# A change to a kernel

A Trainium2 kernel in raw Bass for eight cores. Each change is traced through the code before it is run; then its result is given, and at the end why.

## The inputs

From the reference program:

~~~python
kernel_name = 'mk_macaron_d1_jaxref_1024_81fb5f'
~~~

The reference program's inputs, by name, type and shape, before any split over the cores:

~~~text
L0_attn_u: float32 [8, 2048, 1024]
L0_attn_W_in: float32 [1024, 4384]
L0_attn_conv_w: float32 [2304, 4]
L0_attn_conv_b: float32 [2304]
L0_attn_dt_bias: float32 [32]
L0_attn_A_log: float32 [32]
L0_attn_norm_w: float32 [2048]
L0_attn_norm_b: float32 [2048]
L0_attn_W_out: float32 [2048, 1024]
L0_ffn_qweights: int32 [6, 1024, 1024]
L0_ffn_scales: float32 [6, 1024, 64]
L0_ffn_biases: float32 [6, 1024]
L0_ffn_lora_a: float32 [6, 32, 1024]
L0_ffn_lora_b: float32 [6, 1024, 32]
L0_ffn_ln_gamma: float32 [3, 1024]
L0_ffn_ln_beta: float32 [3, 1024]
~~~

## The kernel

This version passes the check below. Parts that the changes do not touch are left out, as marked.

~~~python
import numpy as np
import ml_dtypes
import concourse.bass as bass
import concourse.mybir as mybir
from concourse.bass_utils import run_bass_kernel_spmd
from concourse.alu_op_type import AluOpType
from contextlib import ExitStack
F32 = mybir.dt.float32
BF16 = mybir.dt.bfloat16
I32 = mybir.dt.int32
AF = mybir.ActivationFunctionType
OP = AluOpType
T = 2048
D = 1024
DI = 2048
DPROJ = 4384
# ... lines 17 to 23 stand in the diff
        "lsqm", "mu", "m2", "lvar", "lln", "lr", "nmr", "ha", "hw", "x1", "xst0", "xst1",
        "xst2", "l1mm", "l2mm", "yev", "ysq", "ystat", "yln", "yr", "ynm", "g", "res",
        "phase", "mconst", "mprep", "alx", "winc", "wi0", "wi1", "wi2", "wi3", "wi4", "wo0",
        "wo1", "xo0", "xo1", "xo2", "ost0", "ost1", "ost2", "projmm", "evac", "halo", "csil",
# ... lines 28 to 34 stand in the diff
    nc = bass.Bass("TRN2", target_bir_lowering=False)
    st = ExitStack()
    def din(name, shape, dt=F32):
        return nc.dram_tensor(name, shape, dt, kind="ExternalInput").ap()
# ... lines 39 to 53 left out
    cbias = din("cbias", [128, 18])
    dtb = din("dtb", [128, 1])
    alog = din("alog", [128, 1])
    identb = din("identb", [128, 128], BF16)
    trimask = din("trimask", [128, 128], BF16)
    mneg = din("mneg", [128, 512], BF16)
    onesbf = din("onesbf", [128, 128], BF16)
    onesf = din("onesf", [128, 128])
    i96 = din("i96", [96, 64], BF16)
    eind = din("eind", [96, 32 * 128], BF16)
    qind = din("qind", [12, 512], BF16)
    out_t = nc.dram_tensor("out", [D, T], F32, kind="ExternalOutput").ap()
    wdq = nc.dram_tensor("wdq", [6, D, D], BF16, kind="Internal").ap()
# ... lines 67 to 70 left out
    s = {n: st.enter_context(nc.semaphore(n)) for n in SEMS}
    def sb(stk, name, shape, dt=F32):
        return stk.enter_context(nc.sbuf_tensor(name, shape, dt))
    hb = sb(st, "hb", [128, 8 * T], BF16)
    onesb_sb = sb(st, "onesb_sb", [128, 128], BF16)
    bc_sb = sb(st, "bc_sb", [128, 48])
    lnw_sb = sb(st, "lnw_sb", [128, 24])
# ... lines 78 to 101 stand in the diff
        bnm = sb(fst, "bnm", [128, 3])
        evm_sb = sb(fst, "evm_sb", [128, 1])
        lbs = sb(fst, "lbs", [128, 4])
        rs = sb(fst, "rs", [128, 2])
        nwc_sb = sb(fst, "nwc_sb", [128, 16])
# ... lines 107 to 119 left out
        return (la_sb if och % 2 == 0 else lb_sb)[:]
# ... lines 121 to 170 stand in the diff
            return [[] for _ in range(16)]
# ... lines 172 to 234 left out
    MIXORDER = mixer_order()
    UPOS = {u: i for i, u in enumerate(MIXORDER)}
    WORDER = [u for u in MIXORDER if u[0] in ("dt", "in", "z")]
    WPOS = {u: i for i, u in enumerate(WORDER)}
# ... lines 239 to 276 left out
    def hchunk(dc, t):
        return hb[:, dc * T + t * 512: dc * T + (t + 1) * 512]
    def ychunk(n, dc):
# ... lines 280 to 298 stand in the diff
            e.wait_ge(s["wb"], (0, 10, 16, 20, 48)[L])
        for dc in range(8):
            mm = e.matmul(out=bank(5), lhsT=onesb_sb[:], rhs=hchunk(dc, t),
                          start=dc == 0, stop=dc == 7)
        mm.then_inc(s["lsum"], 1)
        for dc in range(8):
            if dc % 4 == 0:
                e.wait_ge(s["xsq"], 2 * L + 1 + dc // 4)
            mm = e.matmul(out=bank(6), lhsT=onesb_sb[:], rhs=lsq[:, dc * 512:(dc + 1) * 512],
                          start=dc == 0, stop=dc == 7)
        mm.then_inc(s["lsqm"], 1)
    def pe_deq(e, k):
        w, dc = k // 8, k % 8
# ... lines 312 to 339 left out
        for dc in range(8):
# ... lines 341 to 363 left out
    def pe_linear(e, call, which, n):
# ... lines 365 to 375 left out
        for och in range(8):
# ... lines 377 to 379 left out
            for dc in range(8):
# ... lines 381 to 387 stand in the diff
            if which == 1 and call == 0 and n < 10 and och % 2 == 1:
# ... lines 389 to 404 left out
    def pe_ffn(e, call):
        if call == 0:
            e.wait_ge(s["c_small"], 16 * 8)
            e.wait_ge(s["bsp"], 4)
            for i in range(3):
# ... lines 410 to 423 stand in the diff
            return
# ... lines 425 to 427 left out
        elif kind == "in":
# ... lines 429 to 454 left out
        for dc in range(8):
# ... lines 456 to 503 left out
    def pe_xp(e, t, j):
# ... lines 505 to 507 left out
        src = xslot(t * 18 + 2 + j)
        for q in range(4):
            mm = e.transpose(out=ubank16(u)[:, q * 128:(q + 1) * 128],
                             in_=src[:, q * 128:(q + 1) * 128], identity=idb_sb[:])
        mm.then_inc(s["xpmm"], 1)
    def pe_decay(e, t, j):
        for h in (2 * j, 2 * j + 1):
            k = t * 32 + h
# ... lines 516 to 521 stand in the diff
            e.matmul(out=bank(4 + h % 2), lhsT=elhs[0:108, h * 128:(h + 1) * 128],
                     rhs=third(arhs, t)[0:108, :], start=False, stop=True).then_inc(s["emm"], 1)
    def pe_off(e, t, j):
# ... lines 525 to 527 left out
        if j == 0:
            e.wait_ge(s["sbc"], 16 * t + 16)
# ... lines 530 to 581 left out
    def pe_out(e, t, och):
# ... lines 583 to 585 left out
        for j in range(16):
# ... lines 587 to 589 left out
            if och == 0:
                e.wait_ge(s["yg"], t * 16 + j + 1)
            mm = e.matmul(out=ubank(u),
                          lhsT=wohalf(i)[:, j % 8 * 128:(j % 8 + 1) * 128],
                          rhs=yb[:, j * 512:(j + 1) * 512], start=j == 0, stop=j == 15)
            if j % 8 == 7:
# ... lines 596 to 607 stand in the diff
        pe_proj(e, ("dt", 1, 0))
# ... lines 609 to 615 left out
        for t in range(-1, 4):
# ... lines 617 to 647 left out
            if n < 4:
# ... lines 649 to 655 left out
                if n < 3:
# ... lines 657 to 667 stand in the diff
            e.tensor_copy(out=htile(L % 4, h),
                          in_=xhalf(j).rearrange("p (c t) -> p c t", c=4)).then_inc(s["xbc"], 1)
    def dve_ln_mid(e, L):
        e.wait_ge(s["lsum"], L + 1)
        e.tensor_scalar(out=mu_sb[:], in0=bank(5), scalar1=-1.0 / D, scalar2=None,
                        op0=OP.mult).then_inc(s["mu"], 1)
        e.wait_ge(s["lsqm"], L + 1)
        e.wait_ge(s["m2"], L + 1)
        e.scalar_tensor_tensor(out=v_sb[:], in0=bank(6), scalar=1.0 / D, in1=v_sb[:],
                               op0=OP.mult, op1=OP.subtract).then_inc(s["lvar"], 1)
    def dve_ln_scale(e, L, h):
        if h == 0:
            e.wait_ge(s["lr"], L + 1)
# ... lines 681 to 687 stand in the diff
    def dve_ln_shift(e, L, h):
        e.wait_ge(s["nmr"], L + 1)
        e.wait_ge(s["ha"], 2 * L + h + 1)
        a = e.tensor_tensor(out=htile(L % 4, h), in0=htile(L % 4, h),
                            in1=nmr_sb[:].unsqueeze(1).to_broadcast([128, 4, 512]), op=OP.add)
        if h == 1:
            a.then_inc(s["hw"], 1)
    def dve_ln_apply(e, L):
        for h in range(2):
            dve_ln_scale(e, L, h)
        for h in range(2):
            dve_ln_shift(e, L, h)
# ... lines 700 to 721 left out
    def dve_deq(e, k):
        w, dc = k // 8, k % 8
# ... lines 724 to 735 left out
        if even:
            e.tensor_scalar(out=nm[:], in0=rs[:, 0:1], scalar1=rs[:, 1:2], scalar2=-1.0 / D,
                            op0=OP.add, op1=OP.mult).then_inc(s["nm"], 1)
            e.wait_ge(s["nm"], (w // 2) * 8 + dc + 1)
        e.wait_ge(s["lomm"], k + 1)
        if w >= 4 and dc == 0:
            e.wait_ge(s["l1mm" if w == 4 else "l2mm"], 32)
            e.wait_ge(s["wdqst%d" % (w % 4)], 128)
# ... lines 744 to 755 stand in the diff
        e.wait_ge(s["wb"], 48)
        e.wait_ge(s["spl"], 30)
        e.tensor_copy(out=nwb.rearrange("p (j m) -> p j m", j=16),
                      in_=nwc_sb[:].unsqueeze(2).to_broadcast([128, 16, 128])
                      ).then_inc(s["nwp"], 1)
# ... lines 761 to 783 left out
    def dve_norm(e, N, h):
        e.wait_ge(s["yr"], N + 1)
        e.tensor_tensor(out=yhalf(N, h).rearrange("p (c t) -> p c t", c=4),
                        in0=yhalf(N, h).rearrange("p (c t) -> p c t", c=4),
                        in1=yr_sb[:].unsqueeze(1).to_broadcast([128, 4, 512]),
                        op=OP.mult).then_inc(s["ynm"], 1)
    def dve_res(e, call, n, och):
# ... lines 791 to 793 left out
        e.wait_ge(s["l2mm"], N * 8 + och + 1)
        e.scalar_tensor_tensor(out=hchunk(och, t), in0=bank(G % 3),
                               scalar=bc_sb[:, w * 8 + och:w * 8 + och + 1],
# ... lines 797 to 803 stand in the diff
                                   in0=htile(t, h), scalar=0.5,
                                   in1=xhalf(j).rearrange("p (c t) -> p c t", c=4),
                                   op0=OP.mult, op1=OP.add).then_inc(s["x1"], 1)
# ... lines 807 to 819 stand in the diff
        e.tensor_copy(out=bsp_sb[:, 0:48], in_=bc_sb[:]).then_inc(s["bsp"], 1)
        e.wait_ge(s["bsp"], 1)
        e.tensor_tensor(out=mu_sb[:, 0:48], in0=bc_sb[:], in1=bsp_sb[:, 0:48],
                        op=OP.subtract).then_inc(s["bsp"], 1)
        e.wait_ge(s["bsp"], 2)
        e.tensor_copy(out=bsp_sb[:, 48:96], in_=mu_sb[:, 0:48]).then_inc(s["bsp"], 1)
# ... lines 826 to 857 left out
    def dve_ffn(e, call):
        L0 = call * 8
# ... lines 860 to 872 stand in the diff
        for which, n in PHASES:
            N = call * 12 + n
# ... lines 875 to 886 stand in the diff
# ... lines 887 to 897 left out
                if call == 0 and n >= 10:
# ... lines 899 to 905 stand in the diff
                dve_ln_mid(e, n - 5)
            if n == 11:
                dve_hook(e, call, 2)
            for och in range(8):
# ... lines 910 to 920 left out
                if och == 4:
# ... lines 922 to 925 left out
                    if n < 2:
                        dve_ln_mid(e, L0 + 2 + n)
                    if call == 0 and n == 11:
# ... lines 929 to 940 stand in the diff
            e.wait_ge(s["adt"], t + 1)
            if t:
                e.wait_ge(s["expa"], t)
                e.wait_ge(s["spa"], 6 * t)
        e.tensor_tensor_scan(out=acum[:, q * 128:(q + 1) * 128], data0=onesf_sb[:],
                             data1=dta[:, q * 128:(q + 1) * 128], initial=0.0,
                             op0=OP.mult, op1=OP.add).then_inc(s["scan"], 1)
# ... lines 948 to 999 left out
    def dve_yo(e, t, j):
# ... lines 1001 to 1003 left out
        e.tensor_tensor(out=half(yos, k), in0=bank(7), in1=half(eas, k),
                        op=OP.mult).then_inc(s["yo"], 1)
    def dve_y(e, t, j):
        k = t * 16 + j
        e.wait_ge(s["ydmm"], k + 1)
        e.wait_ge(s["yo"], k + 1)
        e.tensor_tensor(out=half(yts, k), in0=bank(6), in1=half(yos, k),
                        op=OP.add).then_inc(s["ya"], 1)
        e.wait_ge(s["ya"], k + 1)
# ... lines 1013 to 1018 stand in the diff
        e.wait_ge(s["gsq"], t + 1)
        e.wait_ge(s["gm2"], t + 1)
        e.scalar_tensor_tensor(out=gvar[:], in0=ubank(("sq", t, 0)), scalar=1.0 / DI,
                               in1=gvar[:], op0=OP.mult, op1=OP.subtract).then_inc(s["gvar"], 1)
    def dve_sadd(e, t, q):
        for i in range(4):
            k = (t * 4 + q) * 4 + i
            e.wait_ge(s["stmm"], k + 1)
# ... lines 1027 to 1030 left out
    def dve_out(e, t, och):
        o = t * 8 + och
        x = xr[:, (o % 3) * 512:(o % 3) * 512 + 512]
        e.wait_ge(s["omm"], 2 * o + 2)
        e.wait_ge(s["xo%d" % (o % 3)], 16 * (o // 3 + 1))
        e.wait_ge(s["grr"], t + 1)
        e.tensor_tensor(out=ubank(("o", t, och)), in0=ubank(("o", t, och)), in1=grr[:],
                        op=OP.mult).then_inc(s["oscl"], 1)
        e.wait_ge(s["oscl"], o + 1)
        e.scalar_tensor_tensor(out=x, in0=ubank(("o", t, och)), scalar=bw_sb[:, och:och + 1],
                               in1=x, op0=OP.add, op1=OP.add).then_inc(s["oadd"], 1)
# ... lines 1042 to 1053 stand in the diff
        dve_silu(e, 0, 1)
        dve_tok(e, 0)
        dve_gmask(e, 0)
        for j in range(16):
            if j >= 1:
# ... lines 1059 to 1066 stand in the diff
            if t >= 0:
# ... lines 1068 to 1089 left out
            if n < 4:
                for kind, tt, i in loop2_units(t):
                    if kind == "st":
                        dve_sadd(e, n, i)
                    elif kind == "o":
                        dve_out(e, t, i)
# ... lines 1096 to 1108 stand in the diff
        e.wait_ge(s["mu"], L + 1)
        e.activation(out=v_sb[:], in_=mu_sb[:], func=AF.Square).then_inc(s["m2"], 1)
        e.wait_ge(s["lvar"], L + 1)
        e.activation(out=v_sb[:], in_=v_sb[:], func=AF.Ln, bias=eps_sb[:],
                     scale=1.0).then_inc(s["lln"], 1)
        e.wait_ge(s["lln"], L + 1)
        if L:
            e.wait_ge(s["hw"], L)
        e.activation(out=lr_sb[:], in_=v_sb[:], func=AF.Exp, scale=-0.5).then_inc(s["lr"], 1)
# ... lines 1118 to 1136 left out
        for dc in range(8):
# ... lines 1138 to 1148 left out
    def act_ffn(e, call):
        L0 = call * 8
        if call == 0:
            for dst, src in ((onesb_sb[:], onesbf), (sel_sb[:], seld), (bc_sb[:], biasc),
                             (lnw_sb[:], lnw3), (lnb_sb[:], lnb3), (evm_sb[:], evm),
                             (nwc_sb[:], nwc), (nbc_sb[:], nbc)):
                e.dma_start(out=dst, in_=src).then_inc(s["c_small"], 16)
            e.dma_start(out=la_f[:, 0:D], in_=lar[:, 0:D]).then_inc(s["c_la"], 16)
# ... lines 1157 to 1165 stand in the diff
                if n == 0:
                    act_ln_sq(e, L0 + 1)
# ... lines 1168 to 1183 left out
            if call == 0 and n in (9, 10):
                act_ln_r(e, n - 5)
            if call == 0 and n >= 9:
                act_wout(e, (2, 5, 7)[n - 9])
            if call == 0 and n == 10:
# ... lines 1189 to 1194 stand in the diff
                act_ln_sq(e, 6)
# ... lines 1196 to 1204 stand in the diff
        if U >= 3:
# ... lines 1206 to 1279 left out
    def act_gr(e, t):
        e.wait_ge(s["gvar"], t + 1)
        e.activation(out=gvar[:], in_=gvar[:], func=AF.Ln, bias=eps_sb[:], scale=1.0
                     ).then_inc(s["gln"], 1)
        e.wait_ge(s["gln"], t + 1)
        if t:
            e.wait_ge(s["oscl"], 8 * t)
        e.activation(out=grr[:], in_=gvar[:], func=AF.Exp, scale=-0.5).then_inc(s["grr"], 1)
    def act_sbc(e, t, q):
        for i in range(4):
            if t * 4 + q:
# ... lines 1291 to 1302 stand in the diff
        act_dt(e, 0)
        act_zsil(e, 0, 0)
# ... lines 1305 to 1310 stand in the diff
        act_dg(e, 0)
        act_bt(e, 0)
        act_dt_raw(e, 1)
# ... lines 1314 to 1322 stand in the diff
            n = t + 1
# ... lines 1324 to 1350 left out
                        act_zsil(e, n, j)
# ... lines 1352 to 1357 stand in the diff
                        act_zsil(e, n, i)
                    elif kind == "st" and i < 3:
# ... lines 1360 to 1362 left out
    def pool_wout(e, och):
        e.wait_ge(s["wocc"], och + 1)
# ... lines 1365 to 1393 stand in the diff
            e.wait_ge(s["winc"], 16 * 53)
# ... lines 1395 to 1414 left out
            e.tensor_copy(out=dsp[0:96, :], in_=dtr[0:96, :]).then_inc(s["sdp"], 1)
# ... lines 1416 to 1420 left out
            e.tensor_copy(out=dsp[32:64, :], in_=dtr[32:64, :]).then_inc(s["sdp"], 1)
            e.wait_ge(s["sdp"], 5 * t + 3)
            e.tensor_copy(out=dsp[64:96, :], in_=dtr[64:96, :]).then_inc(s["sdp"], 1)
# ... lines 1424 to 1476 left out
    def pool_sgm(e, t, q):
        for i in range(4):
            k = (4 * t + q) * 4 + i
            e.wait_ge(s["sbc"], k + 1)
            if k >= 4:
                e.wait_ge(s["sadd"], k - 3)
            d0 = (t % 2) * 256 + 128 + q * 32 + i * 8
            st = state[:, i * 512:(i + 1) * 512].rearrange("p (h v) -> p h v", h=8)
            e.tensor_tensor(out=st, in0=st,
                            in1=dgt[:, d0:d0 + 8].unsqueeze(2).to_broadcast([128, 8, 64]),
                            op=OP.mult).then_inc(s["sgm"], 1)
    def pool_xr(e, o):
# ... lines 1489 to 1500 stand in the diff
        o = t * 8 + och
        e.wait_ge(s["oadd"], o + 1)
# ... lines 1503 to 1516 stand in the diff
        for j in range(16):
# ... lines 1518 to 1544 left out
        for r in range(3):
            e.wait_ge(s["ost%d" % r], 16 * (11 if r < 2 else 10))
    def sp_x(e, call, j):
        i = j - (0, 16)[call]
        if j >= 3:
# ... lines 1550 to 1558 stand in the diff
                    in_=xdram(src, (i % 8) // 2, i % 2)).then_inc(s["xl%d" % (j % 3)], 16)
# ... lines 1560 to 1566 left out
        w, dc = k // 8, k % 8
# ... lines 1568 to 1571 left out
    def sp_w(e, w):
# ... lines 1573 to 1579 stand in the diff
            e.wait_ge(s["wb"], 48)
        if och >= 2:
            e.wait_ge(s["wocen"], och - 1)
            sp_wstore(e, och - 2)
        e.dma_start(out=wo_f(och), in_=woutp[och]).then_inc(s["wof%d" % (och % 2)], 16)
    def sp_wstore(e, och):
        e.wait_ge(s["wocen"], och + 1)
        e.dma_start(out=woutb[och], in_=wo_n(och)).then_inc(s["wost%d" % (och % 2)], 16)
    def sp_ffn(e, call):
        if call == 0:
            sp_scale(e, 0)
            sp_x(e, 0, 0)
            sp_x(e, 0, 1)
            for k in range(48):
# ... lines 1594 to 1612 stand in the diff
                            ("w", 6), ("w", 7), ("x", 15)):
                if kind == "w":
                    sp_wload(e, i)
                else:
# ... lines 1617 to 1630 stand in the diff
    def sp_wi(e, u):
# ... lines 1632 to 1637 stand in the diff
            U = u[1] * 18 + u[2]
            if U >= 3:
                e.wait_ge(s["cvmm"], U - 2)
            e.dma_start(out=dslot(U), in_=cdgb[u[2]]).then_inc(s["cdl%d" % (U % 3)], 16)
    def sp_wo(e, u):
        o = u[1] * 8 + u[2]
# ... lines 1644 to 1662 stand in the diff
    with nc.Block() as block:
# ... lines 1664 to 1672 stand in the diff
            dve_ffn(e, 0)
            stage_end(e, 1)
            dve_mixer(e)
            stage_end(e, 2)
# ... lines 1677 to 1700 left out
def host_inputs(inputs):
# ... lines 1702 to 1755 left out
    dtb = np.tile(dt_bias.reshape(32, 1), (4, 1))
    alog = np.tile(a_log.reshape(32, 1), (4, 1))
    identb = np.eye(128, dtype=ml_dtypes.bfloat16)
    tri = np.triu(np.ones((128, 128), np.float32)).astype(ml_dtypes.bfloat16)
    mneg = np.tile((np.triu(np.ones((128, 128), np.float32)) - 1.0) * 30000.0, (1, 4))
    mneg = mneg.astype(ml_dtypes.bfloat16)
    onesbf = np.ones((128, 128), dtype=ml_dtypes.bfloat16)
    onesf = np.ones((128, 128), np.float32)
    e3 = np.tile(np.eye(32, dtype=np.float32), (3, 1))
    i96 = np.concatenate([e3, -e3], axis=1).astype(ml_dtypes.bfloat16)
    eind = np.repeat(e3, 128, axis=1).astype(ml_dtypes.bfloat16)
    qind = -np.repeat(np.repeat(np.eye(4, dtype=np.float32), 3, axis=0), 128, axis=1)
    qind = qind.astype(ml_dtypes.bfloat16)
# ... lines 1769 to 1778 left out
def kernel(**inputs):
    in_maps = host_inputs(inputs)
    nc = build_program()
    res = run_bass_kernel_spmd(nc, in_maps, core_ids=list(range(8)))
    out = np.stack([np.asarray(r["out"]).T for r in res.results])
    return out.astype(np.float32)
~~~

## The check

Each version is built for the chip and then run in the instruction-level simulator with its race detector on. The run must end, and the outputs must be finite and agree with the reference within bounds. A version can fail by a data race, a semaphore race, a deadlock, NaN or inf, wrong values, a read of memory that it has not written, or a refusal by the build. The simulator fills memory that was never written with NaN and refuses most reads of bytes that still belong to an earlier tile.

## Change 1, to the kernel above

~~~diff
--- before.py
+++ after.py
@@ -17,7 +17,7 @@
 EPS = 1e-5
 NWI = 5
 NWO = 5
-NMCONST = 16 * 12
+NMCONST = 16 * 8
 SEMS = ("c_small", "c_la", "c_lb", "lab", "bsp", "bmm", "bmean", "bc", "sst", "spl", "q0",
         "q1", "q2", "q3", "scmm", "lomm", "tA", "nm", "wb", "wdqst0", "wdqst1", "wdqst2",
         "wdqst3", "wl0", "wl1", "wl2", "wl3", "xl0", "xl1", "xl2", "xbc", "xsq", "lsum",
@@ -28,7 +28,7 @@
         "dtrd", "dtx", "dtf", "adt", "scan", "expa", "sdp", "spa", "elhs", "tokmm", "dg",
         "dtt", "btmm", "btc", "gmm", "gmk", "xpmm", "xdt", "xdec", "sbc", "sgm", "stmm",
         "sadd", "zsil", "emm", "expe", "em", "offmm", "eamm", "eac", "yo", "ydmm", "ya",
-        "yg", "ysqz", "gsum", "gsq", "gm2", "gvar", "gln", "grr", "omm", "oadd", "xlast", "xlst", "nwp",
+        "yg", "ysqz", "gsum", "gsq", "gm2", "gvar", "gln", "grr", "omm", "oadd", "mrows", "mset", "x2", "xlast", "xlst", "nwp",
         "nbs", "wof0", "wof1", "wocc", "wosc", "womm", "wocen", "wost0", "wost1", "oscl",
         "asp0", "asp1", "cvmm", "xbs", "cdl0", "cdl1", "cdl2", "wo2", "wo3", "wo4")
 def build_program():
@@ -78,24 +78,33 @@
     lnb_sb = sb(st, "lnb_sb", [128, 24])
     eps_sb = sb(st, "eps_sb", [128, 1])
     bw_sb = sb(st, "bw_sb", [128, 8])
+    idb_sb = sb(st, "idb_sb", [128, 128], BF16)
+    tri_sb = sb(st, "tri_sb", [128, 128], BF16)
+    mneg_sb = sb(st, "mneg_sb", [128, 512], BF16)
+    onesf_sb = sb(st, "onesf_sb", [128, 128])
+    i96_sb = sb(st, "i96_sb", [128, 64], BF16)
+    cbh = sb(st, "cbh", [128, 18])
+    dtb_sb = sb(st, "dtb_sb", [128, 1])
+    alog_sb = sb(st, "alog_sb", [128, 1])
+    nega = sb(st, "nega", [128, 2])
     ps = st.enter_context(nc.psum_tensor("ps", [128, 4096], F32))
     with ExitStack() as fst:
         wbuf = sb(fst, "wbuf", [128, 4 * 8 * D], BF16)
+        lsq = sb(fst, "lsq", [128, 8 * 512], BF16)
+        mu_sb = sb(fst, "mu_sb", [128, 512])
+        v_sb = sb(fst, "v_sb", [128, 512])
+        lr_sb = sb(fst, "lr_sb", [128, 512], BF16)
+        nmr_sb = sb(fst, "nmr_sb", [128, 512], BF16)
+        yv_sb = sb(fst, "yv_sb", [128, 512])
+        xh = sb(fst, "xh", [128, 3 * 4 * 512])
         ybuf = sb(fst, "ybuf", [128, 2 * 8 * 512], BF16)
         sqb = sb(fst, "sqb", [128, 8 * 512], BF16)
-        lsq = sb(fst, "lsq", [128, 8 * 512], BF16)
-        xh = sb(fst, "xh", [128, 3 * 4 * 512])
         qi = sb(fst, "qi", [128, 4 * D], I32)
         sstage = sb(fst, "sstage", [128, 2 * D])
         spl = sb(fst, "spl", [128, 2 * 2 * D], BF16)
         la_sb = sb(fst, "la_sb", [128, 2 * D], BF16)
         lb_sb = sb(fst, "lb_sb", [128, 2 * D], BF16)
         sel_sb = sb(fst, "sel_sb", [128, 512], BF16)
-        mu_sb = sb(fst, "mu_sb", [128, 512])
-        v_sb = sb(fst, "v_sb", [128, 512])
-        lr_sb = sb(fst, "lr_sb", [128, 512], BF16)
-        nmr_sb = sb(fst, "nmr_sb", [128, 512], BF16)
-        yv_sb = sb(fst, "yv_sb", [128, 512])
         yr_sb = sb(fst, "yr_sb", [128, 512], BF16)
         bsp_sb = sb(fst, "bsp_sb", [128, 3 * 48], BF16)
         bm_sb = sb(fst, "bm_sb", [128, 24])
@@ -121,50 +130,41 @@
     def bank(i):
         return ps[:, i * 512:(i + 1) * 512]
     with ExitStack() as mst:
+        xdt = sb(mst, "xdt", [128, 4 * DI], BF16)
+        elhs = sb(mst, "elhs", [128, 32 * 128], BF16)
+        arhs = sb(mst, "arhs", [128, 3 * 512], BF16)
+        expa = sb(mst, "expa", [128, 3 * 512], BF16)
+        gms = sb(mst, "gms", [128, 2 * 512], BF16)
+        xdec = sb(mst, "xdec", [128, 2 * DI], BF16)
+        state = sb(mst, "state", [128, DI])
         wi = sb(mst, "wi", [128, NWI * 1024], BF16)
+        xb = sb(mst, "xb", [128, 2 * 512])
+        dtr = sb(mst, "dtr", [128, 512])
+        sbf = sb(mst, "sbf", [128, 4 * DI], BF16)
+        yb = sb(mst, "yb", [128, 16 * 512], BF16)
         wo = sb(mst, "wo", [128, NWO * 1024], BF16)
         zs = sb(mst, "zs", [128, 19 * 512], BF16)
-        yb = sb(mst, "yb", [128, 16 * 512], BF16)
-        xdt = sb(mst, "xdt", [128, 4 * DI], BF16)
-        xdec = sb(mst, "xdec", [128, 2 * DI], BF16)
-        sbf = sb(mst, "sbf", [128, 4 * DI], BF16)
-        state = sb(mst, "state", [128, DI])
         eb = sb(mst, "eb", [128, 2 * 1024], BF16)
+        xr = sb(mst, "xr", [128, 3 * 512])
         pre = sb(mst, "pre", [128, 3 * 516], BF16)
         cd = sb(mst, "cd", [128, 3 * 512], BF16)
-        xb = sb(mst, "xb", [128, 2 * 512])
         th = sb(mst, "th", [128, 2 * 512])
         xf = sb(mst, "xf", [128, 4 * 512], BF16)
         hal = sb(mst, "hal", [128, 18 * 4], BF16)
         bfm = sb(mst, "bfm", [128, 512], BF16)
         cfm = sb(mst, "cfm", [128, 2 * 512], BF16)
         btm = sb(mst, "btm", [128, 512], BF16)
-        gms = sb(mst, "gms", [128, 2 * 512], BF16)
-        elhs = sb(mst, "elhs", [128, 32 * 128], BF16)
-        arhs = sb(mst, "arhs", [128, 3 * 512], BF16)
         dta = sb(mst, "dta", [128, 512])
-        dtr = sb(mst, "dtr", [128, 512])
         acum = sb(mst, "acum", [128, 512])
         dsp = sb(mst, "dsp", [128, 512], BF16)
         ende = sb(mst, "ende", [128, 512], BF16)
         dtt = sb(mst, "dtt", [128, 128])
         dgt = sb(mst, "dgt", [128, 2 * 256])
-        expa = sb(mst, "expa", [128, 3 * 512], BF16)
         eas = sb(mst, "eas", [128, 2 * 512], BF16)
         yos = sb(mst, "yos", [128, 2 * 512], BF16)
         yts = sb(mst, "yts", [128, 2 * 512], BF16)
-        xr = sb(mst, "xr", [128, 3 * 512])
         gvar = sb(mst, "gvar", [128, 512])
         grr = sb(mst, "grr", [128, 512])
-        idb_sb = sb(mst, "idb_sb", [128, 128], BF16)
-        tri_sb = sb(mst, "tri_sb", [128, 128], BF16)
-        mneg_sb = sb(mst, "mneg_sb", [128, 512], BF16)
-        onesf_sb = sb(mst, "onesf_sb", [128, 128])
-        i96_sb = sb(mst, "i96_sb", [128, 64], BF16)
-        cbh = sb(mst, "cbh", [128, 18])
-        dtb_sb = sb(mst, "dtb_sb", [128, 1])
-        alog_sb = sb(mst, "alog_sb", [128, 1])
-        nega = sb(mst, "nega", [128, 2])
     def loop1_units(t):
         n = t + 1
         if n > 3:
@@ -280,19 +280,26 @@
         return ybuf[:, (n % 2) * 4096 + dc * 512:(n % 2) * 4096 + (dc + 1) * 512]
     def yhalf(n, h):
         return ybuf[:, (n % 2) * 4096 + h * 2048:(n % 2) * 4096 + (h + 1) * 2048]
-    def wtile(w, dc):
-        return wbuf[:, (w % 4) * 8192 + dc * D:(w % 4) * 8192 + (dc + 1) * D]
+    def wtile(call, w, dc):
+        i = (w + 2 * call) % 4
+        return wbuf[:, i * 8192 + dc * D:i * 8192 + (dc + 1) * D]
     def xhalf(j):
         return xh[:, (j % 3) * 2048:(j % 3 + 1) * 2048]
     def xdram(src, t, h):
         return src.rearrange("(c p) t -> p c t", p=128)[:, 4 * h:4 * h + 4, t * 512:(t + 1) * 512]
     def stores_on_slot(j):
-        base = 8 if j < 16 else 24
-        earlier = len([i for i in range(8, 16) if i % 3 == j % 3]) if base == 24 else 0
-        return earlier + len([i for i in range(base, j + 1) if i % 3 == j % 3])
+        return len([i for i in range(8, j + 1) if i % 3 == j % 3])
+    def ln_in(e, L, h):
+        if L < 8:
+            e.wait_ge(s["xbc"], 2 * L + h + 1)
+        else:
+            e.wait_ge(s["x2"], 8 * (L - 8) + 4 * h + 4)
     def pe_ln(e, L):
         t = L % 4
-        e.wait_ge(s["xbc"], 2 * L + 2)
+        ln_in(e, L, 1)
+        if L == 8:
+            e.wait_ge(s["expe"], 128)
+            e.wait_ge(s["ya"], 64)
         if L:
             e.wait_ge(s["lvar"], L)
         if 1 <= L <= 4:
@@ -381,7 +388,7 @@
                 if which == 2 and och == 0:
                     e.wait_ge(s["g"], N * 8 + dc + 1)
                 mm = e.matmul(out=bank(G % 3),
-                              lhsT=wtile(w, dc)[:, och * 128:och * 128 + 128],
+                              lhsT=wtile(call, w, dc)[:, och * 128:och * 128 + 128],
                               rhs=hchunk(dc, t) if which == 1 else ychunk(n, dc),
                               start=dc == 0, stop=dc == 7)
             mm.then_inc(s["l1mm" if which == 1 else "l2mm"], 1)
@@ -410,14 +417,11 @@
                 mm = e.matmul(out=bank(7)[:, 0:48], lhsT=onesb_sb[:],
                               rhs=bsp_sb[:, i * 48:(i + 1) * 48], start=i == 0, stop=i == 2)
             mm.then_inc(s["bmm"], 1)
-        pe_ln(e, call * 8)
-        if call == 0:
+            pe_ln(e, 0)
             for k in range(8):
                 pe_deq(e, k)
         for which, n in PHASES:
             pe_linear(e, call, which, n)
-        if call == 0:
-            pe_ln(e, 7)
     def pe_unit_free(e, u):
         k = UPOS[u]
         if k < 4:
@@ -516,6 +520,7 @@
             if k >= 2:
                 e.wait_ge(s["expe"], k - 1)
             if h == 0:
+                e.wait_ge(s["mrows"], 64)
                 e.wait_ge(s["elhs"], 64 * (t + 1))
                 e.wait_ge(s["sadd"], 16 * (t + 1))
             e.matmul(out=bank(4 + h % 2), lhsT=idb_sb[:], rhs=mneg_sb[:], start=True, stop=False)
@@ -596,12 +601,16 @@
                 mm.then_inc(s["omm"], 1)
     def pe_mixer(e):
         e.wait_ge(s["mconst"], NMCONST)
+        e.wait_ge(s["res"], 96)
+        e.wait_ge(s["wocen"], 8)
+        e.wait_ge(s["hw"], 6)
         for u in (("dt", 0, 0), ("in", 0, 0), ("in", 0, 1), ("z", 0, 0), ("z", 0, 1)):
             pe_proj(e, u)
         pe_conv(e, 0, 0)
         pe_conv(e, 0, 1)
         for j in range(2, 6):
             pe_proj(e, ("z", 0, j))
+        pe_ln(e, 7)
         pe_tok(e, 0)
         pe_bt(e, 0)
         pe_G(e, 0)
@@ -657,11 +666,13 @@
                     pe_tok(e, n + 1)
             else:
                 for och in range(8):
+                    if och == 2:
+                        pe_ln(e, 8)
                     pe_out(e, t, och)
     def dve_cast(e, L):
         for h in range(2):
             j = 2 * L + h
-            if L < 4 or L >= 8:
+            if L < 4:
                 e.wait_ge(s["xl%d" % (j % 3)], 16 * (j // 3 + 1))
             else:
                 e.wait_ge(s["x1"], 2 * (L - 4) + h + 1)
@@ -681,7 +692,7 @@
             e.wait_ge(s["mu"], L + 1)
             e.tensor_tensor(out=nmr_sb[:], in0=mu_sb[:], in1=lr_sb[:],
                             op=OP.mult).then_inc(s["nmr"], 1)
-        e.wait_ge(s["xbc"], 2 * L + h + 1)
+        ln_in(e, L, h)
         e.tensor_tensor(out=htile(L % 4, h), in0=htile(L % 4, h),
                         in1=lr_sb[:].unsqueeze(1).to_broadcast([128, 4, 512]),
                         op=OP.mult).then_inc(s["ha"], 1)
@@ -744,12 +755,12 @@
         for h in range(2):
             if even:
                 a = e.scalar_tensor_tensor(
-                    out=wtile(w, dc)[:, h * 512:h * 512 + 512],
+                    out=wtile(0, w, dc)[:, h * 512:h * 512 + 512],
                     in0=qf[:, q0 + h * 512:q0 + h * 512 + 512], scalar=nm[:],
                     in1=bank(5 + h), op0=OP.add, op1=OP.add)
             else:
                 a = e.tensor_tensor(
-                    out=wtile(w, dc)[:, h * 512:h * 512 + 512],
+                    out=wtile(0, w, dc)[:, h * 512:h * 512 + 512],
                     in0=qf[:, q0 + h * 512:q0 + h * 512 + 512], in1=bank(5 + h), op=OP.add)
         a.then_inc(s["wb"], 1)
     def dve_wprep(e):
@@ -797,7 +808,7 @@
                                in1=hchunk(och, t), op0=OP.add, op1=OP.add).then_inc(s["res"], 1)
     def dve_hook(e, call, t):
         for h in range(2):
-            j = (8, 24)[call] + 2 * t + h
+            j = (8, 16)[call] + 2 * t + h
             e.wait_ge(s["xl%d" % (j % 3)], 16 * (j // 3 + 1))
             e.wait_ge(s["res"], (call * 12 + 8 + t) * 8 + 4 * h + 4)
             e.scalar_tensor_tensor(out=xhalf(j).rearrange("p (c t) -> p c t", c=4),
@@ -807,13 +818,19 @@
         if call == 0:
             dve_cast(e, 4 + t)
     def dve_hook_chunk(e, och):
-        j = 30 + och // 4
+        j = 22 + och // 4
         x = xhalf(j)[:, (och % 4) * 512:(och % 4) * 512 + 512]
         if och % 4 == 0:
             e.wait_ge(s["xl%d" % (j % 3)], 16 * (j // 3 + 1))
         e.wait_ge(s["res"], 23 * 8 + och + 1)
         e.scalar_tensor_tensor(out=x, in0=hchunk(och, 3), scalar=0.5, in1=x,
                                op0=OP.mult, op1=OP.add).then_inc(s["xlast"], 1)
+    def dve_mprep(e):
+        e.wait_ge(s["mconst"], NMCONST)
+        e.tensor_scalar(out=cbh[:], in0=cbh[:], scalar1=0.5, scalar2=None, op0=OP.mult)
+        e.wait_ge(s["alx"], 1)
+        e.tensor_scalar(out=nega[:, 1:2], in0=nega[:, 0:1], scalar1=-1.0, scalar2=None,
+                        op0=OP.mult).then_inc(s["mprep"], 1)
     def dve_prep(e):
         e.memset(ap=eps_sb[:], constant=float(EPS))
         e.wait_ge(s["c_small"], 16 * 8)
@@ -860,13 +877,11 @@
         if call == 0:
             dve_split(e, 0)
             dve_prep(e)
-        dve_cast(e, L0)
-        dve_ln_mid(e, L0)
-        if call == 0:
+            dve_cast(e, 0)
+            dve_ln_mid(e, 0)
             dve_deq(e, 0)
             dve_deq(e, 1)
-        dve_ln_apply(e, L0)
-        if call == 0:
+            dve_ln_apply(e, 0)
             for k in range(2, 8):
                 dve_deq(e, k)
             dve_split(e, 1)
@@ -875,12 +890,13 @@
             if which == 1:
                 k0 = 8 + 4 * n
                 if call == 0 and n == 10:
+                    dve_mprep(e)
                     dve_wprep(e)
                 if n >= 10:
                     dve_hook(e, call, n - 10)
                     if call == 0:
                         dve_wout(e, (0, 3)[n - 10])
-                if n == 0:
+                if n == 0 and call == 0:
                     dve_cast(e, L0 + 1)
                 if call == 0 and n == 1:
                     dve_split(e, 2)
@@ -899,7 +915,7 @@
                     dve_wout(e, (1, 4)[n - 10])
                 dve_sq(e, N, 1)
                 continue
-            if n < 2:
+            if n < 2 and call == 0:
                 dve_cast(e, L0 + 2 + n)
             late = call == 0 and n in (9, 10)
             if late:
@@ -929,12 +945,7 @@
                         dve_ln_mid(e, 6)
                 if och == 6 and n < 2:
                     dve_ln_apply(e, L0 + 2 + n)
-        if call == 0:
-            dve_ln_apply(e, 6)
-            dve_hook(e, 0, 3)
-            dve_ln_mid(e, 7)
-            dve_ln_apply(e, 7)
-        else:
+        if call == 1:
             dve_hook_chunk(e, 7)
     def dve_scan(e, t, q):
         if q == 0:
@@ -1013,6 +1024,9 @@
         e.wait_ge(s["zsil"], k + 1)
         if t:
             e.wait_ge(s["omm"], 16 * t)
+        if k == 0:
+            for i in range(13, 16):
+                e.wait_ge(s["xst%d" % (i % 3)], 16 * stores_on_slot(i))
         e.tensor_tensor(out=yb[:, j * 512:(j + 1) * 512], in0=half(yts, k),
                         in1=zslot(t, j), op=OP.mult).then_inc(s["yg"], 1)
     def dve_gvar(e, t):
@@ -1042,12 +1056,9 @@
     def dve_mixer(e):
         e.memset(ap=state[:], constant=0.0)
         e.memset(ap=hal[:], constant=0.0)
-        e.memset(ap=expa[:], constant=0.0)
-        e.wait_ge(s["mconst"], NMCONST)
-        e.tensor_scalar(out=cbh[:], in0=cbh[:], scalar1=0.5, scalar2=None, op0=OP.mult)
-        e.wait_ge(s["alx"], 1)
-        e.tensor_scalar(out=nega[:, 1:2], in0=nega[:, 0:1], scalar1=-1.0, scalar2=None,
-                        op0=OP.mult).then_inc(s["mprep"], 1)
+        e.memset(ap=expa[:], constant=0.0).then_inc(s["mset"], 1)
+        dve_ln_apply(e, 6)
+        dve_hook(e, 0, 3)
         for q in range(4):
             dve_scan(e, 0, q)
         dve_silu(e, 0, 0)
@@ -1059,8 +1070,14 @@
                 dve_silu(e, 0, 1 + j)
             if j >= 3:
                 dve_xdt(e, 0, j - 3)
-            if 8 <= j < 12:
-                dve_scan(e, 1, j - 8)
+            if j == 0:
+                dve_ln_mid(e, 7)
+            if 2 <= j < 4:
+                dve_ln_scale(e, 7, j - 2)
+            if 4 <= j < 6:
+                dve_ln_shift(e, 7, j - 4)
+            if 9 <= j < 13:
+                dve_scan(e, 1, j - 9)
         dve_silu(e, 0, 17)
         for t in range(-1, 4):
             n = t + 1
@@ -1096,13 +1113,21 @@
             else:
                 for och in range(8):
                     dve_out(e, t, och)
+                    if och == 1:
+                        dve_ln_mid(e, 8)
+                    if 3 <= och < 5:
+                        dve_ln_scale(e, 8, och - 3)
+                    if 5 <= och < 7:
+                        dve_ln_shift(e, 8, och - 5)
             if n < 3:
                 dve_tok(e, n + 1)
     def act_ln_sq(e, L):
         for h in range(2):
-            e.wait_ge(s["xbc"], 2 * L + h + 1)
+            ln_in(e, L, h)
             if L:
                 e.wait_ge(s["lsqm"], L)
+            if L == 8:
+                e.wait_ge(s["offmm"], 64)
             e.activation(out=lsq[:, h * 2048:(h + 1) * 2048].rearrange("p (c t) -> p c t", c=4),
                          in_=htile(L % 4, h), func=AF.Square).then_inc(s["xsq"], 1)
     def act_ln_r(e, L):
@@ -1157,9 +1182,8 @@
             e.dma_start(out=lb_f[:, 0:D], in_=lbr[:, 0:D]).then_inc(s["c_lb"], 16)
             e.dma_start(out=la_f[0:64, D:2 * D], in_=lar[0:64, D:2 * D]).then_inc(s["c_la"], 16)
             e.dma_start(out=lb_f[0:64, D:2 * D], in_=lbr[0:64, D:2 * D]).then_inc(s["c_lb"], 16)
-        act_ln_sq(e, L0)
-        act_ln_r(e, L0)
-        if call == 0:
+            act_ln_sq(e, 0)
+            act_ln_r(e, 0)
             e.wait_ge(s["bc"], 1)
         for which, n in PHASES:
             if which == 1:
@@ -1189,6 +1213,9 @@
                 act_wout(e, 6)
             if n < 11:
                 act_r(e, call * 12 + n + 1)
+            if call == 0 and n == 6:
+                e.wait_ge(s["mconst"], NMCONST)
+                e.activation(out=nega[:, 0:1], in_=alog_sb[:], func=AF.Exp).then_inc(s["alx"], 1)
             if n < 2:
                 act_ln_r(e, L0 + 2 + n)
             if call == 0 and n == 11:
@@ -1196,9 +1223,6 @@
                 act_ln_r(e, 6)
             if n < 11:
                 act_gelu(e, call, n + 1)
-        if call == 0:
-            act_ln_sq(e, 7)
-            act_ln_r(e, 7)
     def act_pre(e, t, u):
         U = t * 18 + u
         e.wait_ge(s["projmm"], WPOS[("in", t, u)] + 1)
@@ -1291,12 +1315,11 @@
                 e.wait_ge(s["sadd"], (t * 4 + q) * 4 - 3 + i)
             if t:
                 e.wait_ge(s["offmm"], 16 * t)
+            if t * 4 + q == 0:
+                e.wait_ge(s["hw"], 8)
             e.copy(out=sbf[:, q * DI + i * 512:q * DI + (i + 1) * 512],
                    in_=state[:, i * 512:(i + 1) * 512]).then_inc(s["sbc"], 1)
     def act_mixer(e):
-        e.wait_ge(s["mconst"], NMCONST)
-        e.activation(out=nega[:, 0:1], in_=alog_sb[:], func=AF.Exp).then_inc(s["alx"], 1)
-        e.wait_ge(s["mprep"], 1)
         act_dt_raw(e, 0)
         act_pre(e, 0, 0)
         act_pre(e, 0, 1)
@@ -1305,6 +1328,7 @@
         act_zsil(e, 0, 1)
         act_conv(e, 0, 0)
         act_conv(e, 0, 1)
+        act_ln_sq(e, 7)
         for j in range(2, 6):
             act_zsil(e, 0, j)
         act_expa(e, 0)
@@ -1314,9 +1338,11 @@
         act_dt(e, 1)
         for j in range(16):
             act_pre(e, 0, 2 + j)
+            if j == 0:
+                act_ln_r(e, 7)
             if j >= 1:
                 act_conv(e, 0, 1 + j)
-            if j == 13:
+            if j == 14:
                 act_expa(e, 1)
         act_conv(e, 0, 17)
         for t in range(-1, 4):
@@ -1352,6 +1378,9 @@
             if t >= 0:
                 act_gm2(e, t)
                 act_gr(e, t)
+            if t == 3:
+                act_ln_sq(e, 8)
+                act_ln_r(e, 8)
             if n < 4:
                 for kind, tt, i in loop2_units(t):
                     if kind == "z":
@@ -1365,29 +1394,31 @@
         w = wo_f(och).rearrange("p (j m) -> p j m", j=16)
         e.tensor_tensor(out=w, in0=w, in1=nwc_sb[:].unsqueeze(2).to_broadcast([128, 16, 128]),
                         op=OP.mult).then_inc(s["wosc"], 1)
+    def pool_hook(e, call, i):
+        j = (8, 16)[call] + i
+        e.wait_ge(s["x1"], call * 8 + i + 1)
+        e.dma_start(out=xdram(out_t, i // 2, i % 2),
+                    in_=xhalf(j).rearrange("p (c t) -> p c t", c=4)
+                    ).then_inc(s["xst%d" % (j % 3)], 16)
     def pool_ffn(e, call):
         if call == 0:
             for k in range(48):
                 w, dc = k // 8, k % 8
                 e.wait_ge(s["wb"], k + 1)
                 e.dma_start(out=wdq[w, dc * 128:(dc + 1) * 128, :],
-                            in_=wtile(w, dc)).then_inc(s["wdqst%d" % (w % 4)], 16)
+                            in_=wtile(0, w, dc)).then_inc(s["wdqst%d" % (w % 4)], 16)
                 if k >= 13:
                     e.dma_start(out=winb[k - 13], in_=winp[k - 13]).then_inc(s["winc"], 16)
                 if k >= 30:
                     e.dma_start(out=cdgb[k - 30], in_=cdg[k - 30]).then_inc(s["winc"], 16)
-        for i in range((8, 6)[call]):
+        for i in range(6):
             if call == 0:
-                for och in ((0, 1), (2,), (3,), (4,), (5, 6), (7,), (), ())[i]:
+                for och in ((0, 1), (2,), (3,), (4,), (5, 6), (7,))[i]:
                     pool_wout(e, och)
-            j = (8, 24)[call] + i
-            e.wait_ge(s["x1"], call * 8 + i + 1)
-            e.dma_start(out=xdram(out_t, i // 2, i % 2),
-                        in_=xhalf(j).rearrange("p (c t) -> p c t", c=4)
-                        ).then_inc(s["xst%d" % (j % 3)], 16)
-        last = (15, 29)[call]
-        for j in range(last - 2, last + 1):
-            e.wait_ge(s["xst%d" % (j % 3)], 16 * stores_on_slot(j))
+            pool_hook(e, call, i)
+        if call == 1:
+            for j in range(19, 22):
+                e.wait_ge(s["xst%d" % (j % 3)], 16 * stores_on_slot(j))
         if call == 0:
             for q in range(4):
                 e.wait_ge(s["wdqst%d" % q], 128 * (1 + (q < 2)))
@@ -1489,12 +1520,19 @@
         t, och = o // 8, o % 8
         if o >= 3:
             e.wait_ge(s["ost%d" % (o % 3)], 16 * (o // 3))
+            e.wait_ge(s["x2"], o - 2)
+        if o == 0:
+            for i in range(13, 16):
+                e.wait_ge(s["xst%d" % (i % 3)], 16 * stores_on_slot(i))
         e.dma_start(out=xr[:, (o % 3) * 512:(o % 3) * 512 + 512],
                     in_=out_t[och * 128:(och + 1) * 128, t * 512:(t + 1) * 512]
                     ).then_inc(s["xo%d" % (o % 3)], 16)
     def pool_out(e, t, och):
         pool_store(e, t, och)
         o = t * 8 + och
+        e.wait_ge(s["projmm"], WPOS[("z", t, 15)] + 1)
+        e.tensor_copy(out=hchunk(och, t), in_=xr[:, (o % 3) * 512:(o % 3) * 512 + 512]
+                      ).then_inc(s["x2"], 1)
         if 1 <= o < 30:
             pool_xr(e, o + 2)
     def pool_store(e, t, och):
@@ -1503,14 +1541,15 @@
         e.dma_start(out=out_t[och * 128:(och + 1) * 128, t * 512:(t + 1) * 512],
                     in_=xr[:, (o % 3) * 512:(o % 3) * 512 + 512]).then_inc(s["ost%d" % (o % 3)], 16)
     def pool_mixer(e):
+        pool_hook(e, 0, 6)
+        pool_hook(e, 0, 7)
+        e.wait_ge(s["mset"], 1)
         pool_conv(e, 0, 0)
         pool_conv(e, 0, 1)
-        e.wait_ge(s["mprep"], 1)
         for part in range(3):
             pool_dt(e, 0, part, 1)
         pool_acum(e, 0, 0, 1)
         pool_acum(e, 0, 1, 1)
-        e.wait_ge(s["mconst"], NMCONST)
         pool_elhs(e, 0)
         for o in range(3):
             pool_xr(e, o)
@@ -1550,9 +1589,7 @@
             p = j - 3
             if p < 16:
                 e.wait_ge(s["xbc"], p + 1)
-            elif p < 24:
-                e.wait_ge(s["xbc"], p + 1)
-            if 8 <= p < 16 or p >= 24:
+            if p >= 8:
                 e.wait_ge(s["xst%d" % (p % 3)], 16 * stores_on_slot(p))
         src = xin if call == 0 else out_t
         e.dma_start(out=xhalf(j).rearrange("p (c t) -> p c t", c=4),
@@ -1573,7 +1610,7 @@
         if w >= 4:
             e.wait_ge(s["l1mm" if w == 4 else "l2mm"], 96 + 32)
         for dc in range(8):
-            e.dma_start(out=wtile(w, dc), in_=wdq[w, dc * 128:(dc + 1) * 128, :]
+            e.dma_start(out=wtile(1, w, dc), in_=wdq[w, dc * 128:(dc + 1) * 128, :]
                         ).then_inc(s["wl%d" % (w % 4)], 16)
     def sp_wload(e, och):
         if och == 0:
@@ -1594,19 +1631,19 @@
                 sp_q(e, k)
                 if k in (4, 6, 9, 10, 13, 15):
                     sp_x(e, 0, {4: 2, 6: 3, 9: 4, 10: 5, 13: 6, 15: 7}[k])
+                if k == 20:
+                    for dst, src in ((idb_sb[:], identb), (tri_sb[:], trimask),
+                                     (mneg_sb[:], mneg), (onesf_sb[:], onesf),
+                                     (i96_sb[0:96, :], i96), (cbh[:], cbias), (dtb_sb[:], dtb),
+                                     (alog_sb[:], alog)):
+                        e.dma_start(out=dst, in_=src).then_inc(s["mconst"], 16)
                 if k in (7, 12, 18, 26, 34):
                     sp_scale(e, {7: 1, 12: 2, 18: 3, 26: 4, 34: 5}[k])
         else:
-            sp_x(e, 1, 16)
-            sp_x(e, 1, 17)
-            sp_w(e, 0)
-            sp_x(e, 1, 18)
-            sp_x(e, 1, 19)
-            sp_w(e, 1)
-            for j in range(20, 24):
-                sp_x(e, 1, j)
-            for w in range(2, 6):
+            for w in range(4, 6):
                 sp_w(e, w)
+            for r in range(3):
+                e.wait_ge(s["ost%d" % r], 16 * (11 if r < 2 else 10))
         if call == 0:
             for kind, i in (("w", 0), ("w", 1), ("x", 8), ("x", 9), ("x", 10), ("w", 2), ("w", 3),
                             ("x", 11), ("x", 12), ("w", 4), ("x", 13), ("w", 5), ("x", 14),
@@ -1617,14 +1654,16 @@
                     sp_x(e, 0, i)
             sp_wstore(e, 6)
             sp_wstore(e, 7)
+            for u in WORDER[:NWI]:
+                sp_wi(e, u)
             e.wait_ge(s["wost0"], 64)
             e.wait_ge(s["wost1"], 64)
         else:
             for i in range(8):
-                sp_x(e, 1, 24 + i)
+                sp_x(e, 1, 16 + i)
             for och in range(8):
                 e.wait_ge(s["xlast"], och + 1)
-                x = xhalf(30 + och // 4)[:, (och % 4) * 512:(och % 4) * 512 + 512]
+                x = xhalf(22 + och // 4)[:, (och % 4) * 512:(och % 4) * 512 + 512]
                 e.dma_start(out=out_t[och * 128:(och + 1) * 128, 3 * 512:4 * 512],
                             in_=x).then_inc(s["xlst"], 16)
             e.wait_ge(s["xlst"], 128)
@@ -1632,6 +1671,10 @@
         k = WPOS[u]
         if k >= NWI:
             e.wait_ge(s["projmm"], k - NWI + 1)
+        if k == 0:
+            e.wait_ge(s["winc"], 16 * 53)
+            e.wait_ge(s["l2mm"], 64)
+            e.wait_ge(s["wdqst3"], 128)
         e.dma_start(out=wi[:, (k % NWI) * 1024:(k % NWI + 1) * 1024],
                     in_=winb[wrow(u)]).then_inc(s["wi%d" % (k % NWI)], 16)
         if u[0] == "in":
@@ -1644,19 +1687,31 @@
         for i in (2 * o, 2 * o + 1):
             if i >= NWO:
                 e.wait_ge(s["omm"], i - NWO + 1)
+            if i == 0:
+                for k in range(13, 16):
+                    e.wait_ge(s["xst%d" % (k % 3)], 16 * stores_on_slot(k))
             e.dma_start(out=wohalf(i), in_=woutb[u[2]][:, (i % 2) * 1024:(i % 2 + 1) * 1024]
                         ).then_inc(s["wo%d" % (i % NWO)], 16)
     def sp_mixer(e):
-        for dst, src in ((idb_sb[:], identb), (tri_sb[:], trimask), (mneg_sb[:], mneg), (onesf_sb[:], onesf),
-                         (i96_sb[0:96, :], i96), (elhs[0:96, :], eind),
-                         (arhs[96:108, 0:512], qind), (arhs[96:108, 512:1024], qind),
-                         (arhs[96:108, 1024:1536], qind), (cbh[:], cbias), (dtb_sb[:], dtb), (alog_sb[:], alog)):
-            e.dma_start(out=dst, in_=src).then_inc(s["mconst"], 16)
+        for dst, src in ((elhs[0:96, :], eind), (arhs[96:108, 0:512], qind),
+                         (arhs[96:108, 512:1024], qind), (arhs[96:108, 1024:1536], qind)):
+            e.dma_start(out=dst, in_=src).then_inc(s["mrows"], 16)
         for u in MIXORDER:
-            if u[0] in ("dt", "in", "z"):
+            if u in WORDER[NWI:]:
                 sp_wi(e, u)
             elif u[0] == "o":
                 sp_wo(e, u)
+        e.wait_ge(s["projmm"], len(WORDER))
+        e.wait_ge(s["stmm"], 64)
+        e.wait_ge(s["sadd"], 64)
+        e.wait_ge(s["sbc"], 64)
+        e.wait_ge(s["csil"], 72)
+        e.wait_ge(s["sdp"], 20)
+        sp_w(e, 0)
+        sp_w(e, 1)
+        e.wait_ge(s["ydmm"], 64)
+        sp_w(e, 2)
+        sp_w(e, 3)
     def stage_end(e, k):
         e.drain().then_inc(s["phase"], 1)
         e.wait_ge(s["phase"], 5 * k)
@@ -1664,9 +1719,10 @@
         @block.tensor
         def _(e):
             pe_ffn(e, 0)
-            stage_end(e, 1)
+            e.drain().then_inc(s["phase"], 1)
             pe_mixer(e)
-            stage_end(e, 2)
+            e.drain().then_inc(s["phase"], 1)
+            e.wait_ge(s["oadd"], 32)
             pe_ffn(e, 1)
         @block.vector
         def _(e):
~~~

### Trace

1. The hunks in order.
- `NMCONST` 192 to 128; new semaphores `mrows`, `mset`, `x2`.
- Eight constants and `nega` move to the permanent stack; `fst` and `mst` are reordered, changing which buffers alias.
- `wtile` takes `call`, slot `(w + 2 * call) % 4`; `stores_on_slot` counts one run from 8; `ln_in` is new.
- PE: LN 7 and LN 8 move into the mixer, new waits at its start, `mrows` in `pe_decay`, no phase waits.
- DVE: `dve_mprep` moves into FFN 0; LN 6 apply, hook 3, LN 7 and LN 8 move into the mixer.
- ACT: matching LN moves, `alx` earlier, the `mprep` wait dropped, `hw` wait in `act_sbc`.
- Pool: hooks 6 and 7 move to the mixer; `pool_out` copies `xr` into `hb`.
- SP: constants at k = 20, early `sp_wi`, weights 0 to 3 at the mixer's end, FFN 1 x loads 16 to 23.

2. Space. Permanent: `hb` 32768, `onesb_sb` 256, `bc_sb` 192, `lnw_sb` and `lnb_sb` 192, `eps_sb` 4, `bw_sb` 32, moved constants 2264: 35708 bytes. The `mst` sizes add up to 175784, so the sum of sizes is 211492 against about 208 KiB usable by the Trainium skill's SBUF page. The moved constants were already in that sum. `fst` reaches 174080 after `yr_sb`; the small printed tiles add a few hundred bytes, and some lines are left out. No printed excess.

3. Alias map. wbuf slot 0 (0-16384) is `xdt`; slot 1 is `elhs`, `arhs`, `expa`, `gms`; slot 2 is `xdec`, `state`; slot 3 is `wi`, `xb`, `dtr`. `sbf` (65536-81920) covers `lsq`, `mu_sb`, `v_sb`, `lr_sb`, `nmr_sb`, `yv_sb`. `yb` (81920-98304) covers xh slots 0 and 1; `wo` (98304-108544) covers slot 2 and 2 KiB of `ybuf`. `cd` lies in `qi`.

4. Does the early `sp_wi` overwrite w3? `wi` is in slot 3, used by w3 up to `l2mm` 64 and stored under `wdqst3` 128; both are awaited at k = 0, with `winc` 16*53 (35 + 18 = 53). Its `in` units also write `cd`, inside `qi`. `sp_wstore(e, 7)` has waited `wocen` 8 and `sp_wload` `wb` 48, so dequantisation and output-weight work are through. The address of `wo_n` is left out, and its store is awaited only afterwards; no printed overlap.

5. PE enters the mixer before phase 5. `res` 96 frees banks 0-2 and implies all l2 matmuls, hence the statistics before them; `wocen` 8 frees the wout bank; `hw` 6 means LN 4 and 5 are applied, so t = 0 and 1 are ready. `pre` comes from ACT after its phase wait. t = 2 needs `hw` 7, issued at the start of `dve_mixer`, before the scans later PE work depends on. Can PE's second phase increment satisfy a wait for 5? It follows the whole mixer, which consumes results of every other engine after that wait. It cannot.

6. xh against `yb` and `wo`. Hook 3 writes j = 14, 15. `stores_on_slot`: 13 gives {10, 13} = 2, 14 gives {8, 11, 14} = 3, 15 gives {9, 12, 15} = 3; Pool issues exactly those. The first `yb` write, first `wo` load and first `pool_xr` wait on all three. `dve_cast` also reads slot 2: PE's `pe_ln(e, 7)` waits `xbc` 16, and SP reaches its first `wo` through later `projmm` values. Ordered.

7. LN 7. ACT squares after `xbc` 15 and 16; PE sums after `lvar` 7; DVE middles at j = 0, needing `m2` 8 from ACT's `act_ln_r` directly after `act_pre(0, 2)`. Neither needs DVE at j >= 1, so no cycle. `sbf` is first written after `hw` 8, which is after the last `nmr_sb` read. Could tok, bt or G touch banks 5 or 6 before `dve_ln_mid(e, 7)`? Their banks are in lines left out; the printed users of 4 to 6 are decay, after `sadd` 16, and y. This stays a residual risk.

8. Dropped `mprep` waits. Both orderings with `cbh` and `nega` now come through phase 5, since `dve_mprep` runs at n = 10 and `alx` at ACT's n = 6. The memsets of `hal`, `expa` and `state` were ordered by `mprep` too. Pool has `mset` 1 before `pool_conv`. ACT has no direct wait: its `expa` write should follow the scan and its `state` read `sadd`. Whether ACT touches `hal` is in lines left out; the placement of `mset` fits Pool handling the halo.

9. `mrows`: four DMAs, 64. `elhs` rows 0-95 and `arhs` rows 96-107 are filled under PE's wait at h = 0 in decay. `pool_elhs` lost a wait covering those rows; the matmul uses `elhs[0:108]` and `eind` fills 96, so Pool's part is rows 96-107, disjoint.

10. `x2`. Pool copies fp32 `xr` into bf16 `hb`, both SBUF, legal for GpSimd. `oadd` o + 1 precedes; `projmm` past z(t, 15) protects the chunk. `pool_xr(o + 2)` waits `x2` >= o, its own completed copy. L = 8 needs 4 and 8, L = 11 needs 28 and 32: 32 increments exist.

11. LN 8. ACT waits `offmm` 64 before writing `lsq` over `sbf`; PE waits `expe` 128 (banks 4, 5) and `ya` 64 (bank 6). Trip: PE runs out 0 and 1, then `pe_ln`; DVE runs out 0 and 1, then mid; ACT squares after `act_gr(3)`, which DVE out 0 needs. No cycle. DVE writes `mu_sb` only after `lsum` 9.

12. Weight prefetch. w0 goes to slot 2 after `stmm`, `sadd`, `sbc` 64; w1 to slot 3 after all `projmm`, `csil` 72, `sdp` 20; w2 and w3 after `ydmm` 64. Later w4 and w5 land in slots 2 and 3, guarded by `l1mm` and `l2mm` 128, the last reads of w0 and w1. PE reads `wtile(call, ...)`, the same slots.

13. FFN 1 x: j = 16 is the sixth load of slot 1, 16 // 3 + 1 = 6; `stores_on_slot(19)` = 4. PE waits `oadd` 32 before reusing banks 0-2; `ybuf` writers wait phase 10.

14. No printed place fails. The riskiest new access is LN 8's `lsq` over `sbf`, closed by `e.wait_ge(s["offmm"], 64)`; behind it stand the unseen banks of tok, bt and G, and the unseen reader of `hal`. The forecast is that the version passes.

Verdict before the run: it passes the check (chance of passing: 70 in 100).

### Result

The version passed the check. It also gave the right result on a Trainium2 chip.

## Why change 1 passed

A near version read memory that it had not written, or went out of bounds:

~~~text
RuntimeError: Attempt to read data for sbuf tensor yb (id: 57) accessed memory that's potentially conflicting with
  - lsq (line 73, 
~~~

From that version to this one:

~~~diff
--- before.py
+++ after.py
@@ -132,4 +132,8 @@
     with ExitStack() as mst:
         xdt = sb(mst, "xdt", [128, 4 * DI], BF16)
+        elhs = sb(mst, "elhs", [128, 32 * 128], BF16)
+        arhs = sb(mst, "arhs", [128, 3 * 512], BF16)
+        expa = sb(mst, "expa", [128, 3 * 512], BF16)
+        gms = sb(mst, "gms", [128, 2 * 512], BF16)
         xdec = sb(mst, "xdec", [128, 2 * DI], BF16)
         state = sb(mst, "state", [128, DI])
@@ -151,7 +155,4 @@
         cfm = sb(mst, "cfm", [128, 2 * 512], BF16)
         btm = sb(mst, "btm", [128, 512], BF16)
-        gms = sb(mst, "gms", [128, 2 * 512], BF16)
-        elhs = sb(mst, "elhs", [128, 32 * 128], BF16)
-        arhs = sb(mst, "arhs", [128, 3 * 512], BF16)
         dta = sb(mst, "dta", [128, 512])
         acum = sb(mst, "acum", [128, 512])
@@ -160,5 +161,4 @@
         dtt = sb(mst, "dtt", [128, 128])
         dgt = sb(mst, "dgt", [128, 2 * 256])
-        expa = sb(mst, "expa", [128, 3 * 512], BF16)
         eas = sb(mst, "eas", [128, 2 * 512], BF16)
         yos = sb(mst, "yos", [128, 2 * 512], BF16)
~~~

The place most easily broken is LN 8, whose squares are written into `lsq` while the mixer still runs. `lsq` is 65536-73728 per partition, counted from the common start of the two stacks. In this version xdt, elhs, arhs, expa, gms, xdec, state, wi, xb and dtr fill 0-65536, so `sbf` (65536-81920) lies over it. The last readers of `sbf` are counted by `offmm`, and the ACT line `e.wait_ge(s["offmm"], 64)` stands before the first `lsq` write at `L == 8`. `yb` lies at 81920-98304, past `yv_sb`.

The near version kept elhs, arhs, expa and gms (8192 + 3072 + 3072 + 2048 = 16384 bytes) later in the list. Then `sbf` is at 49152-65536 and `yb` at 65536-81920, over `lsq`. `pe_out` reads `yb` until the last output of t = 3, yet ACT writes the LN 8 squares right after `act_gr(e, 3)`, and no wait in `act_ln_sq` counts `omm`. The message names that pair: a read of `yb` on bytes shared with `lsq`. That the LN 8 squares were the writer is likely, since the message is cut off. The rule comes from the message and the code: an aliasing write must wait for the old buffer's last reader.

The trace in hindsight. The forecast was right. Steps 3 and 11 decided it: the map puts `sbf` over `lsq`, and `offmm` 64 guards it. Step 14 named this same pair as the riskiest access. One step is false in part: step 8 lets ACT's `state` read follow `sadd`, but `if t * 4 + q:` skips that wait for the first reads, the ones the memset must precede; there the new `e.wait_ge(s["hw"], 8)` orders them, since DVE raises `hw` to 8 after the memset. The recount gives sizes of 35708 + 175784 = 211492 bytes against about 208 KiB, `cd` inside `qi`, 35 + 18 = 53 for `winc`, and slots (4 + 2) % 4 = 2 and 3 for w4 and w5. Steps 7 (banks of tok, bt and G), 8 (the reader of `hal`, the ordering of `expa`) and 9 (Pool's rows of `elhs`) rested on left-out lines; the clean run settles those doubts for the simulator, and the chip run gave the right result. Step 3 did not say what order of allocations would have moved `yb` onto `lsq`.

To carry over. When a change reorders aliased allocations and lets one stage start inside another, lay out both stacks in bytes and, for each early write, check that its wait counts the last reader of the buffer now beneath it.
